# Running bisection threshold moved into PSUM bank 7, GpSimd elementwise work split into smaller instructions, and two routing scalings fused

A Trainium2 kernel in raw Bass, reviewed for correctness before it was run.

## The reference

~~~python
import numpy as np
import jax
import jax.numpy as jnp
def _softmax(x, axis=-1):
    return jax.nn.softmax(x, axis=axis)
def _gelu(x):
    return jax.nn.gelu(x, approximate=True)
def _silu(x):
    return jax.nn.silu(x)
def _sigmoid(x):
    return jax.nn.sigmoid(x)
def _layernorm(x, axis=-1, eps=1e-05):
    m = jnp.mean(x, axis=axis, keepdims=True)
    v = jnp.var(x, axis=axis, keepdims=True)
    return (x - m) / jnp.sqrt(v + eps)
def _scatter_add(tgt, idx, src, axis=0):
    return tgt.at[idx].add(src)
def _segment_sum(src, seg, n):
    return jax.ops.segment_sum(src, seg, n)
kernel_name = 'mk_prb_d1_jaxref_r4_d2ff12'
def setup_inputs(seed: int=0):
    np.random.seed(seed)
    _w = jnp.asarray
    def _L0_attn_setup():
        import jax, jax.numpy as jnp
        import numpy as np
        B, S, E, H = (2, 512, 256, 16)
        D = E // H
        NEG_INF = -1e+30
        def alibi_slopes(n_head):
            return jnp.asarray([2.0 ** (-8.0 * (i + 1) / n_head) for i in range(n_head)], dtype=jnp.float32)
        key = jax.random.key(seed)
        ks = jax.random.split(key, 5)
        scale = 0.02
        return {'x': jax.random.normal(ks[0], (B, S, E), dtype=jnp.float32), 'W_kqv': jax.random.normal(ks[1], (E, 3 * E), dtype=jnp.float32) * scale, 'b_kqv': jnp.zeros((3 * E,), dtype=jnp.float32), 'W_proj': jax.random.normal(ks[2], (E, E), dtype=jnp.float32) * scale, 'b_proj': jnp.zeros((E,), dtype=jnp.float32), 'slopes': alibi_slopes(H)}
    _L0_attn_in = _L0_attn_setup()
    def _L0_ffn_setup():
        import jax, jax.numpy as jnp
        import numpy as np
        key = jax.random.key(seed)
        k0, k1, k2, k3 = jax.random.split(key, 4)
        B, S, D, F, E = (8, 512, 256, 512, 8)
        x = jax.random.normal(k0, (B, S, D), dtype=jnp.float32)
        Wg = jax.random.normal(k1, (D, E), dtype=jnp.float32) * 0.02
        W1 = jax.random.normal(k2, (E, D, F), dtype=jnp.float32) * 0.02
        W2 = jax.random.normal(k3, (E, F, D), dtype=jnp.float32) * 0.02
        return {'x': x, 'Wg': Wg, 'W1': W1, 'W2': W2}
    _L0_ffn_in = _L0_ffn_setup()
    _d = {'L0_attn_x': _L0_attn_in['x'], 'L0_attn_W_kqv': _L0_attn_in['W_kqv'], 'L0_attn_b_kqv': _L0_attn_in['b_kqv'], 'L0_attn_W_proj': _L0_attn_in['W_proj'], 'L0_attn_b_proj': _L0_attn_in['b_proj'], 'L0_attn_slopes': _L0_attn_in['slopes'], 'L0_ffn_Wg': _L0_ffn_in['Wg'], 'L0_ffn_W1': _L0_ffn_in['W1'], 'L0_ffn_W2': _L0_ffn_in['W2']}
    _x0 = _d['L0_attn_x']
    _d['L0_attn_x'] = jax.random.normal(jax.random.fold_in(jax.random.key(seed), 1), (8, 512, 256), dtype=_x0.dtype)
    del _x0
    return _d
def reference(L0_attn_x, L0_attn_W_kqv, L0_attn_b_kqv, L0_attn_W_proj, L0_attn_b_proj, L0_attn_slopes, L0_ffn_Wg, L0_ffn_W1, L0_ffn_W2):
    def _L0_attn_ref(x, W_kqv, b_kqv, W_proj, b_proj, slopes):
        import jax, jax.numpy as jnp
        import numpy as np
        B, S, E, H = (2, 512, 256, 16)
        D = E // H
        NEG_INF = -1e+30
        def alibi_slopes(n_head):
            return jnp.asarray([2.0 ** (-8.0 * (i + 1) / n_head) for i in range(n_head)], dtype=jnp.float32)
        b, s, e = x.shape
        kqv = x @ W_kqv + b_kqv
        k, q, v = jnp.split(kqv, 3, axis=-1)
        k = k.reshape(b, s, H, D)
        q = q.reshape(b, s, H, D)
        v = v.reshape(b, s, H, D)
        attn = jnp.einsum('bqhd,bkhd->bhqk', q, k) * (1.0 / jnp.sqrt(jnp.float32(D)))
        i = jnp.arange(s)[:, None]
        j = jnp.arange(s)[None, :]
        rel = (j - i).astype(jnp.float32)
        bias = slopes[:, None, None] * jnp.tril(rel)
        bias = jnp.where(j > i, NEG_INF, bias)
        attn = jax.nn.softmax(attn + bias[None], axis=-1)
        y = jnp.einsum('bhqk,bkhd->bqhd', attn, v).reshape(b, s, e)
        return y @ W_proj + b_proj
    def _L0_ffn_ref(x, Wg, W1, W2):
        import jax, jax.numpy as jnp
        import numpy as np
        B, S, D = x.shape
        E = Wg.shape[1]
        T = B * S
        cap = max(1, T // E)
        xt = x.reshape(T, D)
        logits = xt @ Wg
        probs = jax.nn.softmax(logits, axis=-1)
        pT = probs.T
        _, top_idx = jax.lax.top_k(pT, cap)
        sel = jnp.zeros((E, T), dtype=bool).at[jnp.arange(E)[:, None], top_idx].set(True)
        masked = jnp.where(sel, pT, -jnp.inf)
        assigned = sel.any(axis=0)
        tok2exp = jnp.where(assigned, jnp.argmax(masked, axis=0), jnp.argmax(pT, axis=0))
        weights = jnp.take_along_axis(probs, tok2exp[:, None], axis=1)[:, 0]
        out = jnp.zeros_like(xt)
        for e in range(E):
            gate = jnp.where(tok2exp == e, weights, 0.0)
            h = jax.nn.gelu(xt @ W1[e], approximate=False) @ W2[e]
            out = out + gate[:, None] * h
        return out.reshape(B, S, D)
    x = L0_attn_x
    xn = _layernorm(x, axis=-1)
    x = x + _L0_attn_ref(xn, L0_attn_W_kqv, L0_attn_b_kqv, L0_attn_W_proj, L0_attn_b_proj, L0_attn_slopes) + _L0_ffn_ref(xn, L0_ffn_Wg, L0_ffn_W1, L0_ffn_W2)
    return x
_drawn_inputs = setup_inputs
def setup_inputs(seed=0):
    import zlib
    import numpy as np
    out = dict(_drawn_inputs(seed))
    spreads = {'L0_attn_b_kqv': (0.0, 0.278), 'L0_attn_b_proj': (0.0, 0.1)}
    factors = {'L0_ffn_Wg': 4.0, 'L0_ffn_W1': 3.803, 'L0_ffn_W2': 3.721, 'L0_attn_slopes': 2.909}
    for name, (base, spread) in spreads.items():
        noise = np.random.default_rng([zlib.crc32(name.encode()), seed]).standard_normal(out[name].shape)
        drawn = base * np.exp(spread * noise) if base else spread * noise
        out[name] = jnp.asarray(drawn.astype(out[name].dtype))
    for name, factor in factors.items():
        out[name] = (out[name] * factor).astype(out[name].dtype)
    return out
~~~

## The kernel before

This version passed the check below.

Parts that the change does not touch are left out, as marked.

~~~python
from contextlib import ExitStack
import concourse.bass as bass
from concourse import mybir
F32, F16, BF16 = mybir.dt.float32, mybir.dt.float16, mybir.dt.bfloat16
I32, U32 = mybir.dt.int32, mybir.dt.uint32
U8 = mybir.dt.uint8
ALU = mybir.AluOpType
ACT = mybir.ActivationFunctionType
AX = mybir.AxisListType.X
P = 128
B, S, E, H, D = 8, 512, 256, 16, 16
T = B * S
NT = T // P
TB = S // P
EC = E // P
X, FF = 8, 512
FC = FF // P
CAP = T // X
SLOTS = 8
AHEAD = 4
OUT_BANKS = (4, 6, 5, 7)
HID_BANKS = (2, 0)
PAIRS = len(HID_BANKS)
HID = 3
ROWS_FIRST = 3
ROWS_EARLY = 4
TILES = NT + X
WORK = TILES - 1
HG = 4
NG = H // HG
NP = H // 2
WS = 256.0
WQ = 16.0
SCORE = 1.0 / (4.0 * WQ * WQ)
POS = 32.0
SHIFT = 32768.0
NEG = -1e30 / SCORE
FAR_Q = -60000.0
EPS = 1e-5
HALF = 64
R_DATA = 3
BLOCKS = 3
ROWS = BLOCKS * D
R_SHIFT = R_DATA + ROWS
R_FREE = R_SHIFT + 2
QROWS = ROWS + 2
FARS = HALF - R_FREE
FAR = -(-S // (2 * FARS + 1))
MID = 256
VW = D + 1
ROW = 2 * E + 4
BITS = 30
ROUTED = 4
SCATTERS = [(5, 2), (5, 3), (6, 0), (6, 1), (6, 2), (6, 3), (7, 0), (7, 1)]
PER_EXPERT = NT // X
FILLS = 10
TURNED = 6 * NG
HALVES = 3
NO_TOKEN = 1 << 20
UNITS = [((0, 3),), ((1, 3),), ((0, 2), (0, 0)), ((1, 2), (1, 0)), ((0, 1), (1, 1))]
NU = len(UNITS)
PIECES = [(0, (0,)), (1, (0,)), (0, (1, 3)), (1, (1, 3)), (None, (2,))]
PARTS = [(c, j) for c in range(2) for j in range(len(PIECES))]
NSJ = len(PARTS)
SLOTS_ROW = NSJ * NG
LEAD = 10
EARLY_C = {1: 0, 3: 1}
EARLY = len(EARLY_C) + TB
MASKED = 7
V_LAST = SLOTS_ROW * (B - 1)
LAST_BANKS = (4, 5, 0, 1, 2, 3)
STEPS = [(0, u) for u in (1, 8, 15, 22, 29, 36)] + [(n, u) for n in range(1, ROUTED) for u in (2, 8, 14)]
at_slot = lambda n, u: (n + u // SLOTS_ROW, u % SLOTS_ROW // NSJ, u % NSJ)
COUNT_AT = {at_slot(n, u): it for it, (n, u) in enumerate(STEPS)}
TOTAL_AT = {at_slot(n, u + 5): it for it, (n, u) in enumerate(STEPS)}
TAKE_AT = {at_slot(n, u + 6): it for it, (n, u) in enumerate(STEPS)}
assert 2 * len(STEPS) == BITS
UNITS_BY = lambda n, u: min((n * SLOTS_ROW + u + LEAD) // 2, NU * NG * (B - 1))
UNITS_AT = lambda n, u: range(UNITS_BY(n, u) if n + u else 0, UNITS_BY(n, u + 1))
TURN = SLOTS_ROW - LEAD + 1
PROJECT = {(2, 7): 0, (2, 9): 1, (3, 4): 2, (3, 7): 3}
RESIDUAL = {(2, 8): 0, (3, 0): 1, (3, 5): 2, (3, 8): 3}
W_AT = (0, 512, 1024, 896)
W_ALL = 1280
PIECES_AT = {3: (0,), 6: (1, 2, 3)}
PIECES_LAST = {5: (0,), 7: (1, 2, 3)}
NQ = 4
def layer(nc, x, w_kqv, b_kqv, w_proj, b_proj, slopes, wg, w1, w2, out):
    x_t = x.rearrange("b (t p) e -> b p t e", p=P)
    qk_d = [nc.dram_tensor(f"{n}_parts", [B, 2, r, NP * S], F16, kind="Internal").ap() for n, r in (("k", ROWS), ("q", QROWS))]
    xa_d = nc.dram_tensor("x_plus_attention", [T, E], F32, kind="Internal").ap()
    ws_d = nc.dram_tensor("expert_parts", [X, P, 2, 2, 1024], F16, kind="Internal").ap()
    xs_d = nc.dram_tensor("sorted_rows", [TILES * P, ROW], F16, kind="Internal").ap()
    xs_words = xs_d.bitcast(I32)
    out_rows = out.rearrange("b s e -> (b s) e")
    xa_t = xa_d.rearrange("(b t p) e -> b p t e", p=P, t=TB)
    with ExitStack() as ctx:
        sb_at = {}
        def sb(name, shape, dt):
            sb_at[name] = -(-nc.sbuf_base // 32) * 32
            return ctx.enter_context(nc.sbuf_tensor(name, shape, dt))
        def sem(name):
            return ctx.enter_context(nc.semaphore(name))
        def sems(name, n=2):
            return [sem(f"{name}{i}") for i in range(n)]
        ps = ctx.enter_context(nc.psum_tensor("ps", [P, 8, 512], F32))
        bank = [ps[:, i, :] for i in range(8)]
        id16 = sb("id16", [P, P], F16)
        idb = sb("idb", [P, P], BF16)
        idf = sb("idf", [P, P], F32)
        ones = sb("ones", [P, P], BF16)
        tri = sb("tri", [P, P], BF16)
        own = sb("own", [P, P], BF16)
        maxmask = sb("maxmask", [P, P], BF16)
        bits = sb("bits", [P, BITS // 2, 3], U32)
        epst = sb("epst", [P, 1], F32)
        tables = sb("tables", [P, 3 * X * NT + TILES * X], F32)
        seg, rank8, lim = (tables[:, i * X * NT:(i + 1) * X * NT].rearrange("p (e t) -> p e t", e=X) for i in range(3))
        sno = tables[:, 3 * X * NT:].rearrange("p (s e) -> p s e", e=X)
        x_last = tables[:, 0:TB * E].rearrange("p (t e) -> p t e", t=TB)
        iot = sb("iot", [P, TILES * X], I32)
        w_h = sb("w_h", [P, EC, 3 * E + X], F16)
        w_l = sb("w_l", [P, EC, 3 * E + X], F16)
        bqk = sb("bqk", [P, 4], F32)
        wp = sb("wp", [P, 2, E], F32)
        bv = sb("bv", [P, 2], F32)
        xb = sb("xb", [P, E], F32)
        sl = sb("sl", [P, 7, H], F32)
        slb = sb("slb", [P, 3, H], F16)
# ... lines 130 to 133 left out
        xnp = sb("xnp", [P, NT, ROW], F16)
        ysb = sb("ysb", [P, 2, S], F32)
        yt = sb("yt", [P, S // 32, 32], F32)
        rec = sb("rec", [P, S // 32], F32)
        rec_wide = sb("rec_wide", [P, S], F32)
        yn_all = sb("yn", [P, 2 + HALVES, S], F32)
        yn, yp = yn_all[:, 0:2], yn_all[:, 2:]
        xr = sb("xr", [P, TB, E], F32)
        mx = sb("mx", [P, 2, 2, NP, TB], F32)
# ... lines 143 to 171 left out
        K_POS, K_ONES = slice(0, 3), slice(32, 34)
        K_FAR, Q_FAR = slice(64, 64 + 2 * FARS), slice(96, 96 + 2 * FARS)
# ... lines 174 to 260 left out
        def hidden(s):
            b = HID_BANKS[s % PAIRS]
            return ps[:, b:b + 2, :].rearrange("p b (f j n) -> p (b f) j n", f=FC // 2, j=2)
        def halves(st, rows):
            return [st[HALF * e + rows.start:HALF * e + rows.stop] for e in range(2)]
        def high_part(q):
            x_, a_, j = q // 2 % X, q // (2 * X), q % 2
            return w2_h[:, x_, j * 512:(j + 1) * 512] if a_ else wq_part[j][0]
# ... lines 269 to 274 left out
        def _(sp):
# ... lines 276 to 283 left out
            sp.dma_start(bv[:, :], b_kqv[2 * E:3 * E].rearrange("(i p) -> p i", p=P),
                         allow_slow_non_contiguous=True).then_inc(cst_in, 16)
            sp.dma_start(xb[:, :], b_proj.partition_broadcast(P)).then_inc(cst_in, 16)
            def constant_rows():
                sp.wait_ge(consts, 1)
                sp.wait_ge(zeros, 4)
                def constants(dst, src):
                    n = dst.shape[0]
                    sp.dma_start(dst, c_rows[src][:, None, :].broadcast_to([n, dst.shape[1], S])).then_inc(rows_in[0], 16)
                for e in range(2):
                    r0 = HALF * e
# ... lines 295 to 323 left out
            for n in range(B):
                if n == 1:
                    sp.wait_ge(const_made, 11)
                    sp.dma_start(qk_d[1][:, :, ROWS:QROWS, :].rearrange("b a r m -> (b a) (r m)"),
                                 empty[0:2 * B, 0:S][:, None, :].broadcast_to([2 * B, 2 * NP, S])).then_inc(zrows_in, 16)
                if n == 2:
                    constant_rows()
# ... lines 331 to 345 left out
            def load_quarter(q):
                x_, a_, j = q // 2 % X, q // (2 * X), q % 2
                after(sp, we_lo, q - 1)
                if a_ == 0:
                    sp.dma_start(wq[j], w1[x_, j * P:(j + 1) * P, :]).then_inc(we_in[j], 16)
                else:
                    sp.dma_start(wq[j].rearrange("p (k f) -> p k f", k=2),
                                 w2[x_, 2 * j * P:2 * (j + 1) * P, :]
                                 .rearrange("(k p) f -> p k f", p=P)).then_inc(we_in[j], 16)
            def store_quarter(q):
                x_, a_, j = q // 2 % X, q // (2 * X), q % 2
                sp.wait_ge(we_lo, q + 1)
                for part in range(a_, 2):
                    sp.dma_start(ws_d[x_, :, part, a_, j * 512:(j + 1) * 512], wq_part[j][part]).then_inc(we_out[j], 16)
            def shift_rows(n):
                sp.wait_ge(c_made, n + 1)
                for e in range(2 if n else 1):
                    shift_half(sp, n, e)
            def pack(G):
                half, r0 = G // 2, HALF * (G % 2)
                sp.wait_ge(y_normal, G + 1)
                if half >= HALVES:
                    sp.wait_ge(pj_made, TB * ((half - HALVES) // 2 + 1))
                for j in range(HG):
                    sp.dma_start(yp[r0 + D * j:r0 + D * (j + 1), half % HALVES, :], yn[32 * j:32 * j + D, G % 2, :]
# ... lines 371 to 455 left out
        def _(pool):
# ... lines 457 to 464 left out
            mark(pool.memset(epst[:, :], EPS))
            pool.sem_inc(const_made, 1)
            for m in (id16, idb, idf):
                pool.affine_select(out=m[:, :], in_=m[:, :], compare_op=ALU.not_equal, fill=1.0, base=0,
                                   pattern=[[-1, P]], channel_multiplier=1).then_inc(const_made, 1)
            def halves_of_rows(n):
                pool.wait_ge(xn_made, n + 1)
                v = xnp[:, n * TB:(n + 1) * TB, :]
                mark(pool.tensor_copy(v[:, :, 0:E], xn))
                pool.tensor_tensor(v[:, :, E:2 * E], xn, v[:, :, 0:E], ALU.subtract).then_inc(xw_made, 1)
            for e in range(2):
                pool.memset(qs[:, 1, e].rearrange("r c n -> r (c n)").bitcast(F32), 0.0).then_inc(zeros, 1)
# ... lines 477 to 480 left out
            step[0] += 3
            mark(pool.memset(maxmask[:, :], 0.0))
            blocks = own[:, :].rearrange("p (e a) -> p e a", e=X)
            mark(pool.affine_select(out=blocks, in_=blocks, compare_op=ALU.is_ge, fill=0.0, base=0,
                                    pattern=[[-P // X, X], [0, P // X]], channel_multiplier=1))
            mark(pool.affine_select(out=blocks, in_=blocks, compare_op=ALU.is_ge, fill=0.0, base=P // X - 1,
                                    pattern=[[P // X, X], [0, P // X]], channel_multiplier=-1))
            pool.affine_select(out=tri[:, :], in_=tri[:, :], compare_op=ALU.is_ge, fill=-1.0, base=-1,
                               pattern=[[1, P]], channel_multiplier=-1).then_inc(const_made, 1)
            pool.affine_select(out=maxmask[:, :], in_=maxmask[:, :], compare_op=ALU.is_ge, fill=NEG, base=0,
                               pattern=[[-1, P]], channel_multiplier=1).then_inc(const_made, 1)
            pool.memset(seg[:, :, :], 1.0).then_inc(const_made, 1)
            for p in range(2):
                pool.memset(vt[:, 4 * p:4 * p + 4].rearrange("p b t h w -> p (b t h) w")[:, :, D:VW], 1.0).then_inc(const_made, 1)
            pool.memset(empty[:, :], 0.0).then_inc(const_made, 1)
            pool.memset(thr[:, :], 0.0).then_inc(const_made, 1)
            halves_of_rows(1)
            mark(pool.iota(posi[K_POS, :], pattern=[[int(POS), S]], base=-MID * int(POS), channel_multiplier=0))
            mark(pool.tensor_copy(c_rows[K_POS, :], posi[K_POS, :]))
            mark(pool.memset(c_rows[K_ONES, :], SHIFT))
            mark(pool.memset(c_rows[K_FAR, :], SHIFT))
            mark(pool.affine_select(out=c_rows[K_FAR, :], in_=c_rows[K_FAR, :], compare_op=ALU.is_ge, fill=0.0, base=-FAR,
                                    pattern=[[1, S]], channel_multiplier=-FAR))
            mark(pool.memset(c_rows[Q_FAR, :], 0.0))
            mark(pool.affine_select(out=c_rows[Q_FAR, :], in_=c_rows[Q_FAR, :], compare_op=ALU.is_ge, fill=FAR_Q, base=-FAR,
                                    pattern=[[1, S]], channel_multiplier=-FAR))
            pool.sem_inc(consts, 1)
            halves_of_rows(2)
            pool.wait_ge(sl_made, 1)
            for e in range(2):
                mark(pool.tensor_copy(qs[0:3, e, 0], sl[0:3, 6, :].rearrange("p (c e) -> p e c", e=2)[:, e][:, :, None]
                                      .broadcast_to([3, NP, S])))
            pool.sem_inc(al_made, 2)
            halves_of_rows(3)
            base = 11
# ... lines 516 to 521 left out
            mark(pool.iota(xnp[:, :, 2 * E:2 * E + 2].bitcast(I32).rearrange("p t a -> p (t a)"), pattern=[[P, NT]], base=0,
                           channel_multiplier=1))
            pool.wait_ge(const_made, base)
            mark(pool.memset(seg[:, :, 0:1], 0.0))
            for k in range(BITS // 2):
                for j in range(3):
                    pool.memset(bits[:, k, j:j + 1], (j + 1) << (BITS - 2 - 2 * k)).then_inc(pool_step, 1)
            step[0] += 3 * BITS // 2
            for k in range(SLOTS):
                pool.memset(place[:, k:k + 1], float(X ** k)).then_inc(pool_step, 1)
            step[0] += SLOTS
            mark(pool.memset(empty[:, 2 * E:2 * E + 2].bitcast(I32), NO_TOKEN))
            pool.sem_inc(consts, 1)
            halves_of_rows(4)
            for n in range(5, B):
                halves_of_rows(n)
            def expert_low(q):
                j = q % 2
                pool.wait_ge(we_hi, q + 1)
                pool.tensor_tensor(wq_part[j][1], wq[j], high_part(q), ALU.subtract).then_inc(we_lo, 1)
            def normalise(G):
                pool.wait_ge(rec_made, G + 1)
                if G >= 2:
                    pool.wait_ge(yp_in[(G - 2) % NG], 16 * HG * ((G - 2) // NG + 1))
                pool.tensor_tensor(yn[:, G % 2, :], ysb[:, G % 2, :], rec_wide[:, :], ALU.mult).then_inc(y_normal, 1)
            def add_bias(n):
                if n < B - 1:
                    pool.wait_ge(xr_in, 16 * (n + 1))
                else:
                    pool.wait_ge(x_last_in, 16)
                rows = xr[:, :, :] if n < B - 1 else x_last
                pool.tensor_tensor(rows, rows, xb[:, None, :].broadcast_to([P, TB, E]), ALU.add).then_inc(xr_made, 1)
            def scatter(t):
                pool.indirect_dma_start(out=xs_words, out_offset=bass.IndirectOffsetOnAxis(ap=pos[:, t:t + 1].bitcast(U32), axis=0),
                                        in_=xnp[:, t, :].bitcast(I32), in_offset=None).then_inc(scattered[t // PER_EXPERT], 16)
            pool.wait_ge(bias_made, 1)
            for q in range(NQ):
                expert_low(q)
            def empty_list(part):
                n_ = TILES // FILLS
                pool.dma_start(xs_words.rearrange("(s p) c -> p s c", p=P)[:, part * n_:(part + 1) * n_, :],
                               empty[:, :].bitcast(I32)[:, None, :].broadcast_to([P, n_, ROW // 2])).then_inc(list_init, 16)
            for n in range(B):
                for g in range(NG):
                    G = NG * n + g
                    for c in range(2):
                        pool.wait_ge(exp_made, NSJ * G + (c + 1) * len(PIECES))
                        h0 = HG * (g % 2) + 2 * c
                        for h in (h0, h0 + 1) if n < MASKED else ():
                            c0 = h * W_ALL if h < 7 else h * W_ALL + P - S
                            v = flat[:, c0:c0 + 3 * S].rearrange("p (t q) -> p t q", q=S)
                            v = v[:, :, 0:P] if h < 7 else v[:, :, S - P:S]
                            pool.affine_select(out=v, in_=v, compare_op=ALU.is_ge, fill=0.0, base=0,
                                               pattern=[[0, 3], [1, P]], channel_multiplier=-1).then_inc(sel_made, 1)
# ... lines 576 to 627 left out
        def _(act):
# ... lines 629 to 637 left out
            for n in (1, 2):
                act.dma_start(xin[n], x_t[n]).then_inc(x_in[n], 16)
            act.wait_ge(const_made, 1)
            act.activation(std[:, 0:1], epst[:, 0:1], ACT.Sqrt, bias=epst[:, 0:1]).then_inc(act_step, 1)
            act.wait_ge(act_step, 1)
            root(0)
            act.wait_ge(w_in, 96)
            for k in range(EC):
                act.activation(w_h[:, k, 0:2 * E].rearrange("p (c d h) -> p c d h", d=D, h=8),
                               wk_f[:, k, 0:2 * E].rearrange("p (c h d) -> p c d h", d=D, h=8),
                               ACT.Copy, scale=WQ).then_inc(w_split, 1)
            act.activation(w_h[:, :, 2 * E:], wk_f[:, :, 2 * E:], ACT.Copy, scale=WS).then_inc(w_split, 1)
            act.activation(bqk[:, :], bqk[:, :], ACT.Copy, scale=WQ).then_inc(act_step, 1)
            act.wait_ge(act_step, 2)
            take_rows(0)
            root(1)
            for n in range(B):
# ... lines 655 to 667 left out
                for t in range(TB):
                    act.wait_ge(v_made, 4 * n + t + 1)
                    vb = bank[6 + t % 2]
                    act.activation(vt[:, n, t, :, 0:D], vb[:, 0:E].rearrange("p (h d) -> p h d", h=H), ACT.Copy, scale=1.0 / WS)
                    act.activation(lg[:, 4 * n + t, :], vb[:, E:E + X], ACT.Copy, scale=1.0 / WS).then_inc(v_used, 1)
            act.wait_ge(lg_made, 1)
            act.activation(pe8[:, :, :], lg[:, :, :], ACT.Exp).then_inc(exp8, 1)
            def expert_high(q):
# ... lines 676 to 678 left out
                act.activation(high_part(q), wq[j], ACT.Copy, scale=WS)
                act.activation(wq[j], wq[j], ACT.Copy, scale=WS).then_inc(we_hi, 1)
            def copy_y(G):
                act.wait_ge(y_made, G + 1)
                after(act, y_normal, G - 1)
                act.activation(ysb[:, G % 2, :], bank[6], ACT.Copy).then_inc(y_copied, 1)
            for q in range(NQ):
                if q == 2:
# ... lines 687 to 689 left out
            for n in range(B):
                for g in range(NG):
                    G = NG * n + g
# ... lines 693 to 718 left out
            def gelu(s):
                q = s % HID
                act.wait_ge(h_summed, s + 1)
                act.activation(hg[:, q, :], hg[:, q, :], ACT.Gelu, scale=1.0 / WS).then_inc(hg_made, 1)
            def high(s):
                q = s % HID
# ... lines 725 to 734 left out
        def _(dve):
# ... lines 736 to 774 left out
            def slope_parts():
                al = slice(0, 3)
                dve.wait_ge(sl_in, 16)
                dve.wait_ge(const_made, 4)
                mark(dve.tensor_scalar(sl[al, 1, :], sl[al, 0, :], 1.0 / (SCORE * POS), None, ALU.mult))
                for r in range(3):
# ... lines 781 to 788 left out
            def row_max(n1, g, k):
# ... lines 790 to 792 left out
                if k == NU - 1:
                    last = dve.tensor_reduce(mx[:, n1 % 2, :, 2 * g:2 * g + 2, 1],
                                             ps[:, 2 * (u % 2):2 * (u % 2) + 2, :].rearrange("p e (c n) -> p e c n", c=2),
                                             AX, ALU.max)
                for c, t in UNITS[k][:0 if k == NU - 1 else None]:
                    w = P * (t + 1)
                    last = dve.tensor_reduce(mx[:, n1 % 2, :, 2 * g + c, t], ps[:, 2 * (u % 2):2 * (u % 2) + 2, c0:c0 + w],
# ... lines 800 to 802 left out
            for n in range(B):
# ... lines 804 to 807 left out
                for c in range(4):
                    dve.wait_ge(hi_made, 4 * n + c + 1)
                    dve.scalar_tensor_tensor(out=pt[n % 2][c][:, 1, :], in0=bank[2 + c], scalar=bqk[:, c:c + 1],
                                             in1=pt[n % 2][c][:, 0, :], op0=ALU.add, op1=ALU.subtract).then_inc(lo_made, 1)
                    if n == B - 1 and c in EARLY_C:
                        row_max(0, EARLY_C[c] // NU, EARLY_C[c] % NU)
                if n < B - 1:
                    dve.wait_ge(t_made, n + 2)
                    after(dve, v_made, 4 * n)
                    dve.tensor_copy(xt[(n + 1) % 2][:, 1].rearrange("p k n -> p (k n)"), bank[1].bitcast(F16)).then_inc(t_used, 1)
                if n == 0:
                    slope_parts()
            for u in range(len(EARLY_C), EARLY):
                row_max(0, u // NU, u % NU)
            dve.wait_ge(v_used, NT)
            dve.wait_ge(consts, 2)
            bc = lambda ap: ap[:, :, None].broadcast_to([P, NT, X])
            mark(dve.tensor_reduce(r32[:, 0, :], lg[:, :, :], AX, ALU.max))
            mark(dve.tensor_tensor(lg[:, :, :], lg[:, :, :], bc(r32[:, 0, :]), ALU.subtract))
            dve.sem_inc(lg_made, 1)
            dve.memset(bank[6], 0.0).then_inc(y_zero, 1)
            dve.wait_ge(bias_made, 1)
            dve.tensor_tensor(xb[:, :], bank[7][:, 0:E], xb[:, :], ALU.add).then_inc(xb_made, 1)
            def make_shift(n1):
                dve.wait_ge(ct_made, n1 + 1)
                if n1 >= 1:
                    dve.wait_ge(c_in[(n1 - 1) % 2], 64 * ((n1 - 1) // 2 + 1))
                v = bank[7][0:HALF, 256:256 + P]
                mark(dve.tensor_scalar(cc[:, 0, :], v, -1.0 / SHIFT, None, ALU.mult))
                dve.scalar_tensor_tensor(out=cc[:, 1, :], in0=v, scalar=-1.0 / SHIFT, in1=cc[:, 0, :],
                                         op0=ALU.mult, op1=ALU.subtract).then_inc(c_made, 1)
            def invert(G):
                dve.wait_ge(y_copied, G + 1)
                if G >= TURNED:
                    dve.wait_ge(y_normal, G)
                mark(dve.transpose(yt[:, :, :].rearrange("p b c -> p (b c)"), ysb[:, G % 2, :]))
                mark(dve.reciprocal(rec[:, :], yt[:, :, D]))
                if G >= TURNED:
                    mark(dve.tensor_tensor(yt[:, :, 0:D], yt[:, :, 0:D], rec[:, :, None].broadcast_to([P, S // 32, D]), ALU.mult))
                    dve.wait_ge(yp_in[(G - 2) % NG], 16 * HG * ((G - 2) // NG + 1))
                    dve.transpose(yn[:, G % 2, :], yt[:, :, :].rearrange("p b c -> p (b c)")).then_inc(y_normal, 1)
                    return
                after(dve, y_normal, G)
                dve.transpose(rec_wide[:, :], rec[:, :, None].broadcast_to([P, S // 32, 32])
                              ).then_inc(rec_made, 1)
            def residual(n, t, src):
                dve.wait_ge(xr_made, n + 1)
                dve.wait_ge(pj_made, TB * n + t + 1)
                dve.tensor_tensor(xr[:, t, :], src, xr[:, t, :], ALU.add).then_inc(xadd_made, 1)
            for u in range(EARLY, NG * NU):
                row_max(0, u // NU, u % NU)
            make_shift(0)
            dve.wait_ge(exp8, 1)
            mark(dve.tensor_reduce(r32[:, 1, :], pe8[:, :, :], AX, ALU.add))
            mark(dve.reciprocal(r32[:, 2, :], r32[:, 1, :]))
            mark(dve.tensor_tensor(pr[:, :, :].rearrange("p e t -> p t e"), pe8[:, :, :], bc(r32[:, 2, :]), ALU.mult))
            dve.sem_inc(pr_made, 1)
            def turn_back():
                dve.wait_ge(prt_made, 1)
                mark(dve.tensor_copy(prt, bank[7][:, 0:256]))
            def bisect_count(it):
                mark(dve.tensor_tensor(cand[:, :].bitcast(U32), thr[:, :].bitcast(U32).broadcast_to([P, 3]), bits[:, it, :],
                                       ALU.bitwise_or))
                with nc.allow_low_precision("counts up to 256 are exact"):
                    for j, marks in enumerate((hit, gtb, third)):
                        last = dve.tensor_scalar(marks[:, :, :], prt_e, cand[:, j:j + 1], None,
                                                 ALU.is_ge, ALU.add, accum_out=cnt1[:, j:j + 1])
                last.then_inc(cnt_made, 1)
            def bisect_take(it):
                dve.wait_ge(tot_made, it + 1)
                mark(dve.tensor_scalar(acc[:, :], bank[7][:, 384:387], float(CAP), None, ALU.is_ge, ALU.add, accum_out=met[:, :]))
                dve.sem_inc(tot_read, 1)
                mark(dve.tensor_scalar(found[:, :], met[:, :], float(1 << (BITS - 2 - 2 * it)), None, ALU.mult))
                mark(dve.tensor_tensor(thr[:, :].bitcast(U32), thr[:, :].bitcast(U32), found[:, :].bitcast(U32), ALU.bitwise_or))
                if it == BITS // 2 - 1:
                    dve.sem_inc(thr_made, 1)
            e8 = lambda ap: ap[:, :, None].broadcast_to([P, X, NT])
            t32 = lambda ap: ap[:, None, :].broadcast_to([P, X, NT])
            by_t = lambda ap: ap[:, :, :].rearrange("p e t -> p t e")
            TT = lambda *a, **k: mark(dve.tensor_tensor(*a, **k))
            def offsets(dst, k):
                dve.wait_ge(rt_pe, k)
                fl = lambda a_: a_[:, :, :].rearrange("p e t -> p (e t)")
                mark(dve.tensor_tensor_scan(fl(dst), fl(seg), bank[7][:, 256:512], 0.0, ALU.mult, ALU.add))
                mark(dve.tensor_copy(r8[:, 2, :], dst[:, :, NT - 1]))
                TT(dst[:, :, :], bank[7][:, 0:256].rearrange("p (e t) -> p e t", e=X), dst[:, :, :], ALU.add)
                dve.sem_inc(marks_read, 1)
            def mark_ties():
                dve.wait_ge(prt_made, 2)
                mark(dve.tensor_copy(thr8[:, :], bank[7][:, 0:P].rearrange("p (e a) -> p e a", e=X)[:, :, 0]))
                TT(gtb[:, :, :], pr[:, :, :], e8(thr8), ALU.is_gt)
                with nc.allow_low_precision("counts up to 32 are exact"):
                    mark(dve.tensor_reduce(cnt[:, :], gtb[:, :, :], AX, ALU.add))
                dve.sem_inc(cnt_made, 1)
                TT(hit[:, :, :], pr[:, :, :], e8(thr8), ALU.is_equal)
            def places_left():
                dve.wait_ge(tot_made, BITS // 2 + 1)
                mark(dve.tensor_scalar(r8[:, 0, :], bank[7][:, 384:384 + X], -1.0, float(CAP), ALU.mult, ALU.add))
                dve.sem_inc(rt_dve, 1)
            def pick():
                offsets(rr[0], 1)
                TT(rr[0][:, :, :], rr[0][:, :, :], e8(r8[:, 0, :]), ALU.is_lt)
                TT(rr[0][:, :, :], rr[0][:, :, :], hit[:, :, :], ALU.mult)
                TT(rr[0][:, :, :], rr[0][:, :, :], gtb[:, :, :], ALU.max)
            def rank():
                mark(dve.tensor_reduce(r32[:, 0, :], by_t(rr[0]), AX, ALU.max))
                TT(rr[0][:, :, :], rr[0][:, :, :], t32(r32[:, 0, :]), ALU.is_ge)
                TT(rr[1][:, :, :], rr[0][:, :, :], pr[:, :, :], ALU.mult)
                mark(dve.scalar_tensor_tensor(out=rr[1][:, :, :], in0=rr[0][:, :, :], scalar=-1.0, in1=rr[1][:, :, :],
                                              op0=ALU.add, op1=ALU.add))
                mark(dve.tensor_reduce(r32[:, 1, :], by_t(rr[1]), AX, ALU.max))
                TT(rr[1][:, :, :], rr[1][:, :, :], t32(r32[:, 1, :]), ALU.is_equal)
            def choose():
                TT(rr[1][:, :, :], rr[1][:, :, :], rank8[:, :, :], ALU.mult)
                mark(dve.tensor_reduce(r32[:, 2, :], by_t(rr[1]), AX, ALU.max))
                TT(hit[:, :, :], rr[1][:, :, :], t32(r32[:, 2, :]), ALU.is_equal)
                dve.sem_inc(rt_dve, 1)
            def weigh():
                TT(rr[1][:, :, :], hit[:, :, :], pr[:, :, :], ALU.mult)
                mark(dve.tensor_reduce(r32[:, 3, :], by_t(rr[1]), AX, ALU.max))
                mark(dve.tensor_scalar(r32[:, 3, :], r32[:, 3, :], 1.0 / WS, None, ALU.mult))
                offsets(rr[0], 2)
            def lay_tiles():
                TT(rr[1][:, :, :], e8(r8[:, 2, :]), lim[:, :, :], ALU.is_gt)
                mark(dve.tensor_reduce(r8[:, 3, :], rr[1][:, :, :], AX, ALU.add))
                mark(dve.memset(r8[:, 0, :], 1.0))
                mark(dve.tensor_tensor_scan(r8[:, 4, :], r8[:, 0, :], r8[:, 3, :], 0.0, ALU.mult, ALU.add))
                TT(r8[:, 5, :], r8[:, 4, :], r8[:, 3, :], ALU.subtract)
                mark(dve.tensor_scalar(r8[:, 5, :], r8[:, 5, :], float(P), None, ALU.mult))
            def place_tokens():
                TT(rr[0][:, :, :], rr[0][:, :, :], e8(r8[:, 5, :]), ALU.add)
                TT(rr[0][:, :, :], rr[0][:, :, :], hit[:, :, :], ALU.mult)
                mark(dve.tensor_reduce(r32[:, 4, :], by_t(rr[0]), AX, ALU.add))
                mark(dve.tensor_copy(pos[:, :], r32[:, 4, :]))
                mark(dve.tensor_copy(xnp[:, :, 2 * E + 2:].bitcast(F32).rearrange("p t a -> p (t a)"), r32[:, 3, :]))
                dve.sem_inc(pos_made, 1)
            def list_experts():
                dve.wait_ge(list_init, 16 * FILLS)
                TT(ecmp[:, :, :], r8[:, 4, :][:, None, :].broadcast_to([P, TILES, X]), sno[:, :, :], ALU.is_le)
                mark(dve.tensor_reduce(eidf[:, :], ecmp[:, :, :], AX, ALU.add))
                mark(dve.tensor_scalar(eidf[:, :], eidf[:, :], float(X - 1), None, ALU.min))
                groups = lambda ap: ap.rearrange("p (a s) -> p a s", s=SLOTS)
                TT(groups(eidf[:, :]), groups(eidf[:, :]), place[:, None, :].broadcast_to([P, TILES // SLOTS, SLOTS]),
                   ALU.mult)
                mark(dve.tensor_reduce(r8[:, 0, 0:TILES // SLOTS], groups(eidf[:, :]), AX, ALU.add))
                mark(dve.tensor_copy(codes[:, :], r8[:, 0, 0:TILES // SLOTS]))
                dve.sem_inc(pos_made, 1)
            R = ROUTED
            routing = {(R, 0, 2): mark_ties, (R, 0, 6): places_left, (R, 1, 0): pick, (R, 2, 2): rank, (R, 3, 2): choose,
# ... lines 957 to 977 left out
            def sum_up(s):
                q = s % HID
                dve.wait_ge(cross_out, s + 1)
                v = hg[:, q, :].rearrange("p (f n) -> p f n", f=FC)
                dve.tensor_tensor(v, hidden(s)[:, :, 0, :], v, ALU.add).then_inc(h_summed, 1)
            def low(s):
                q = s % HID
                dve.wait_ge(hh_made, s + 1)
                dve.tensor_tensor(hh[:, q, 1, :], hg[:, q, :], hh[:, q, 0, :], ALU.subtract).then_inc(hl_made, 1)
            def combine(s, k, q):
                dve.wait_ge(o_made, s + 1)
                dve.wait_ge(xg_in[q], k * 16 + 16)
                after(dve, ob_out[q], k * 16)
                dve.scalar_tensor_tensor(out=ob[:, q, :], in0=bank[OUT_BANKS[q % len(OUT_BANKS)]][:, 0:E],
                                         scalar=token[:, q, 1:2].bitcast(F32), in1=xg[:, q, :],
                                         op0=ALU.mult, op1=ALU.add).then_inc(ob_made, 1)
            invert(NG * B - 2)
            invert(NG * B - 1)
            dve.wait_ge(xr_made, B)
            for j in range(2):
                dve.wait_ge(pj_made, TB * (B - 1) + 2 * j + 2)
                v = x_last[:, 2 * j:2 * j + 2, :]
                dve.tensor_tensor(v, bank[7 - 2 * j].rearrange("p (t e) -> p t e", t=2), v, ALU.add).then_inc(xadd_made, 2)
            sum_up(0)
            sum_up(1)
# ... lines 1003 to 1012 left out
        def _(pe):
            pe.wait_ge(const_made, 4)
            def six(out, lhs, rhs):
                terms = [(0, 0), (0, 1), (1, 0)]
# ... lines 1017 to 1050 left out
            def early_unit(u):
                if u == 0:
# ... lines 1053 to 1055 left out
                    pe.wait_ge(rows_in[2], 16)
                    pe.wait_ge(const_made, 11)
                if u == 1:
                    pe.wait_ge(lo_made, 4 * (B - 1) + 2)
                max_unit(0, u // NU, u % NU)
            W = (w_h, w_l)
# ... lines 1062 to 1132 left out
            def project(n, t, halves_, dst, begin=True):
# ... lines 1134 to 1138 left out
                if halves_[-1] == 1:
                    last.then_inc(pj_made, 1)
            def total(it):
                pe.wait_ge(cnt_made, it + 1)
                pe.matmul(bank[7][:, 384:387], own[:, :], cnt1[:, :], start=True, stop=True).then_inc(tot_made, 1)
            def over_limit():
                pe.wait_ge(cnt_made, BITS // 2 + 1)
                pe.matmul(bank[7][:, 384:384 + X], ones[:, :], cnt[:, :], start=True, stop=True).then_inc(tot_made, 1)
            def turn_chances():
# ... lines 1148 to 1152 left out
            def turn_limits():
                pe.wait_ge(thr_made, 1)
                pe.transpose(bank[7][:, 0:P], thr[:, 0:1].broadcast_to([P, P]), idf[:, :]).then_inc(prt_made, 1)
            for u in range(EARLY, NG * NU):
                max_unit(0, u // NU, u % NU)
# ... lines 1158 to 1168 left out
            for n in range(B):
                for g in range(NG):
                    G = NG * n + g
# ... lines 1172 to 1253 left out
            def last_strip(G):
                pe.wait_ge(y_normal, G + 1)
                for t in range(TB):
                    last = pe.matmul(last_dst(t), yn[:, G % 2, t * P:(t + 1) * P], wp_wide[:, G % 2, :],
# ... lines 1258 to 1288 left out
_INS = ['L0_attn_x', 'L0_attn_W_kqv', 'L0_attn_b_kqv', 'L0_attn_W_proj', 'L0_attn_b_proj', 'L0_attn_slopes',
        'L0_ffn_Wg', 'L0_ffn_W1', 'L0_ffn_W2']
def kernel(**inputs):
# ... lines 1292 to 1297 left out
    for name in _INS:
        a = _np.ascontiguousarray(inputs[name])
        arrays[f"in_{name}_dram"] = a
        args.append(nc.dram_tensor(f"in_{name}_dram", a.shape, _mybir.dt.from_np(a.dtype), kind="ExternalInput").ap())
    args.append(nc.dram_tensor("out_0_dram", (B, S, E), _mybir.dt.float32, kind="ExternalOutput").ap())
# ... lines 1303 to 1306 left out
~~~

## The change

The change aims to reduce contention for the SBUF port shared by VectorE and GpSimd. The running threshold of the expert-capacity bisection lives in one spare column of PSUM bank 7, so each threshold OR has at most one SBUF input. Only the final threshold goes back to SBUF, for the transpose that follows. Long GpSimd `tensor_tensor` operations are cut into halves or per-tile pieces. The 1/WS and 128× scalings are folded into neighbouring `scalar_tensor_tensor` instructions to save two VectorE operations.

~~~diff
--- before.py
+++ after.py
@@ -104,8 +104,9 @@
         def sems(name, n=2):
             return [sem(f"{name}{i}") for i in range(n)]
         ps = ctx.enter_context(nc.psum_tensor("ps", [P, 8, 512], F32))
         bank = [ps[:, i, :] for i in range(8)]
+        thr_ps = bank[7][:, 400:401]
         id16 = sb("id16", [P, P], F16)
         idb = sb("idb", [P, P], BF16)
         idf = sb("idf", [P, P], F32)
         ones = sb("ones", [P, P], BF16)
@@ -492,9 +493,9 @@
             pool.memset(seg[:, :, :], 1.0).then_inc(const_made, 1)
             for p in range(2):
                 pool.memset(vt[:, 4 * p:4 * p + 4].rearrange("p b t h w -> p (b t h) w")[:, :, D:VW], 1.0).then_inc(const_made, 1)
             pool.memset(empty[:, :], 0.0).then_inc(const_made, 1)
-            pool.memset(thr[:, :], 0.0).then_inc(const_made, 1)
+            pool.sem_inc(const_made, 1)
             halves_of_rows(1)
             mark(pool.iota(posi[K_POS, :], pattern=[[int(POS), S]], base=-MID * int(POS), channel_multiplier=0))
             mark(pool.tensor_copy(c_rows[K_POS, :], posi[K_POS, :]))
             mark(pool.memset(c_rows[K_ONES, :], SHIFT))
@@ -537,21 +538,27 @@
                 halves_of_rows(n)
             def expert_low(q):
                 j = q % 2
                 pool.wait_ge(we_hi, q + 1)
-                pool.tensor_tensor(wq_part[j][1], wq[j], high_part(q), ALU.subtract).then_inc(we_lo, 1)
+                for half in (slice(0, 256), slice(256, 512)):
+                    last = pool.tensor_tensor(wq_part[j][1][:, half], wq[j][:, half], high_part(q)[:, half], ALU.subtract)
+                last.then_inc(we_lo, 1)
             def normalise(G):
                 pool.wait_ge(rec_made, G + 1)
                 if G >= 2:
                     pool.wait_ge(yp_in[(G - 2) % NG], 16 * HG * ((G - 2) // NG + 1))
-                pool.tensor_tensor(yn[:, G % 2, :], ysb[:, G % 2, :], rec_wide[:, :], ALU.mult).then_inc(y_normal, 1)
+                for half in (slice(0, S // 2), slice(S // 2, S)):
+                    last = pool.tensor_tensor(yn[:, G % 2, half], ysb[:, G % 2, half], rec_wide[:, half], ALU.mult)
+                last.then_inc(y_normal, 1)
             def add_bias(n):
                 if n < B - 1:
                     pool.wait_ge(xr_in, 16 * (n + 1))
                 else:
                     pool.wait_ge(x_last_in, 16)
                 rows = xr[:, :, :] if n < B - 1 else x_last
-                pool.tensor_tensor(rows, rows, xb[:, None, :].broadcast_to([P, TB, E]), ALU.add).then_inc(xr_made, 1)
+                for t in range(TB):
+                    last = pool.tensor_tensor(rows[:, t, :], rows[:, t, :], xb[:, :], ALU.add)
+                last.then_inc(xr_made, 1)
             def scatter(t):
                 pool.indirect_dma_start(out=xs_words, out_offset=bass.IndirectOffsetOnAxis(ap=pos[:, t:t + 1].bitcast(U32), axis=0),
                                         in_=xnp[:, t, :].bitcast(I32), in_offset=None).then_inc(scattered[t // PER_EXPERT], 16)
             pool.wait_ge(bias_made, 1)
@@ -825,8 +832,9 @@
             mark(dve.tensor_reduce(r32[:, 0, :], lg[:, :, :], AX, ALU.max))
             mark(dve.tensor_tensor(lg[:, :, :], lg[:, :, :], bc(r32[:, 0, :]), ALU.subtract))
             dve.sem_inc(lg_made, 1)
             dve.memset(bank[6], 0.0).then_inc(y_zero, 1)
+            mark(dve.memset(thr_ps, 0.0))
             dve.wait_ge(bias_made, 1)
             dve.tensor_tensor(xb[:, :], bank[7][:, 0:E], xb[:, :], ALU.add).then_inc(xb_made, 1)
             def make_shift(n1):
                 dve.wait_ge(ct_made, n1 + 1)
@@ -865,9 +873,9 @@
             def turn_back():
                 dve.wait_ge(prt_made, 1)
                 mark(dve.tensor_copy(prt, bank[7][:, 0:256]))
             def bisect_count(it):
-                mark(dve.tensor_tensor(cand[:, :].bitcast(U32), thr[:, :].bitcast(U32).broadcast_to([P, 3]), bits[:, it, :],
+                mark(dve.tensor_tensor(cand[:, :].bitcast(U32), thr_ps.bitcast(U32).broadcast_to([P, 3]), bits[:, it, :],
                                        ALU.bitwise_or))
                 with nc.allow_low_precision("counts up to 256 are exact"):
                     for j, marks in enumerate((hit, gtb, third)):
                         last = dve.tensor_scalar(marks[:, :, :], prt_e, cand[:, j:j + 1], None,
@@ -877,9 +885,10 @@
                 dve.wait_ge(tot_made, it + 1)
                 mark(dve.tensor_scalar(acc[:, :], bank[7][:, 384:387], float(CAP), None, ALU.is_ge, ALU.add, accum_out=met[:, :]))
                 dve.sem_inc(tot_read, 1)
                 mark(dve.tensor_scalar(found[:, :], met[:, :], float(1 << (BITS - 2 - 2 * it)), None, ALU.mult))
-                mark(dve.tensor_tensor(thr[:, :].bitcast(U32), thr[:, :].bitcast(U32), found[:, :].bitcast(U32), ALU.bitwise_or))
+                to = thr[:, :] if it == BITS // 2 - 1 else thr_ps
+                mark(dve.tensor_tensor(to.bitcast(U32), thr_ps.bitcast(U32), found[:, :].bitcast(U32), ALU.bitwise_or))
                 if it == BITS // 2 - 1:
                     dve.sem_inc(thr_made, 1)
             e8 = lambda ap: ap[:, :, None].broadcast_to([P, X, NT])
             t32 = lambda ap: ap[:, None, :].broadcast_to([P, X, NT])
@@ -922,21 +931,21 @@
                 mark(dve.tensor_reduce(r32[:, 2, :], by_t(rr[1]), AX, ALU.max))
                 TT(hit[:, :, :], rr[1][:, :, :], t32(r32[:, 2, :]), ALU.is_equal)
                 dve.sem_inc(rt_dve, 1)
             def weigh():
-                TT(rr[1][:, :, :], hit[:, :, :], pr[:, :, :], ALU.mult)
+                mark(dve.scalar_tensor_tensor(out=rr[1][:, :, :], in0=hit[:, :, :], scalar=1.0 / WS, in1=pr[:, :, :],
+                                              op0=ALU.mult, op1=ALU.mult))
                 mark(dve.tensor_reduce(r32[:, 3, :], by_t(rr[1]), AX, ALU.max))
-                mark(dve.tensor_scalar(r32[:, 3, :], r32[:, 3, :], 1.0 / WS, None, ALU.mult))
                 offsets(rr[0], 2)
             def lay_tiles():
                 TT(rr[1][:, :, :], e8(r8[:, 2, :]), lim[:, :, :], ALU.is_gt)
                 mark(dve.tensor_reduce(r8[:, 3, :], rr[1][:, :, :], AX, ALU.add))
                 mark(dve.memset(r8[:, 0, :], 1.0))
                 mark(dve.tensor_tensor_scan(r8[:, 4, :], r8[:, 0, :], r8[:, 3, :], 0.0, ALU.mult, ALU.add))
                 TT(r8[:, 5, :], r8[:, 4, :], r8[:, 3, :], ALU.subtract)
-                mark(dve.tensor_scalar(r8[:, 5, :], r8[:, 5, :], float(P), None, ALU.mult))
             def place_tokens():
-                TT(rr[0][:, :, :], rr[0][:, :, :], e8(r8[:, 5, :]), ALU.add)
+                mark(dve.scalar_tensor_tensor(out=rr[0][:, :, :], in0=e8(r8[:, 5, :]), scalar=float(P), in1=rr[0][:, :, :],
+                                              op0=ALU.mult, op1=ALU.add))
                 TT(rr[0][:, :, :], rr[0][:, :, :], hit[:, :, :], ALU.mult)
                 mark(dve.tensor_reduce(r32[:, 4, :], by_t(rr[0]), AX, ALU.add))
                 mark(dve.tensor_copy(pos[:, :], r32[:, 4, :]))
                 mark(dve.tensor_copy(xnp[:, :, 2 * E + 2:].bitcast(F32).rearrange("p t a -> p (t a)"), r32[:, 3, :]))
~~~

## The check

The check is the build for the chip, then a run in the instruction-level simulator with its race detector on. The run must end, and the outputs must be finite and agree with the reference within bounds. The ways it can end:

A. it passes
B. a data race: two accesses to the same memory (SBUF, PSUM or DRAM) that nothing orders, a PSUM bank conflict among them
C. a semaphore race: a wait that different increments can meet, or an increment or clear that is not ordered with a wait and can change what the wait sees
D. deadlock or hang: instructions wait on each other for ever, whether the build finds the cycle, the simulator stops, or the run times out
E. NaN or inf turns up in an output or on the way
F. wrong values: finite, but they differ from the reference by more than the check allows
G. a read of memory that was never written or still holds another tile's data, or an access out of bounds
H. the build refuses the kernel: no space, an operand or instruction that the hardware rules do not allow, or a check of the builder such as low-precision accumulation
I. the chip stops the program with an error

## The review, before the run

**Bank 7 (least trust).** `thr_ps = bank[7][:, 400:401]` joins a bank that PE keeps writing. In the code shown, PE or its readers use columns 0:256 (bias, chances, limits), 256:384 (shift), 384:387 (`total`) and 384:392 (`over_limit`), and, after the bisection, all of `bank[7]` (the `x_last` addition). `offsets` reads 256:512 only after the bisection. Column 400 therefore appears free, and `start=True` on neighbours clears written-bits but not data, so the value should survive. The destination of `project` is hidden, but the layout suggests 0:256.

Disjoint columns are not enough. The Trainium skill (PSUM — Partial Sum Buffer) says two engines in the same bank and quadrant collide even at different columns. The old code appears to respect this. `dve.sem_inc(tot_read, 1)` is not needed for the bytes of 384:387, because `total(it+1)` already waits on `cnt_made`. It makes sense only as protection of the whole bank.

*Initial clear.* The order on DVE is `wait_ge(v_used, NT)`, two ops on `lg`, `memset(bank[6])`, `mark(dve.memset(thr_ps, 0.0))`, and only then `dve.wait_ge(bias_made, 1)`. PE's bias matmul writes `bank[7][:, 0:E]` on all partitions and then raises `bias_made`. It needs bank 7 free of the last V tile, which `v_used` gives, so both sides start from the same event. The new `mark` orders only DVE against itself. `row_max` 2 to 5 come before the clear, and `row_max(EARLY)` comes after the bias wait, so the max-unit chain gives no edge either. Unless a hidden line makes the bias matmul wait for the clear, nothing orders the two writes. One line lower the clear would be safe.

*Inside the loop.* `tot_read` is still raised before the OR that reads and writes `thr_ps`, and `bisect_count` reads it again later. PE code is unchanged.
- For n = 1..3 the last take is slot 20 and the first projection slot 27. If PE reuses the max banks after `row_max` of two units before, unit 18 at slot 27 needs unit 16 from slot 23, which orders it.
- For n = 0, count 4 is in slot 29 and the turn seems to be at slot 31. The last `row_max` for that turn (unit 19) is also in slot 29. Safety depends on the hidden order inside that slot.
- `total` against the threshold is safe: `cnt_made` follows the read, and the next take waits on `tot_made`.

**Semaphore `const_made`.** Increments 5 to 10 come from tri, maxmask, seg, two vt memsets and `empty`; the bare `pool.sem_inc(const_made, 1)` keeps the total at 11. It is not behind a `mark`, so it may fire before `empty` completes. The visible waits are 1, 4 and 11 (`base` starts at 11). A wait for 11 still needs every increment, and earlier marked operations protect 4. Only a hidden wait between 5 and 10 would suffer.

**GpSimd splits.** `expert_low` halves cover 512 columns, `normalise` halves cover S = 512, and `add_bias` covers four rows of E. Each increments once, on the last instruction, so totals are unchanged. The pieces are disjoint and complete in issue order on each core. Readers still wait on `we_lo`, `y_normal` and `xr_made`.

**Numerics.** `hit * (1/256) * pr` is an exact power-of-two scaling. `r8[:,5]*128 + rr[0]` equals the old pair for these small integers. No visible line other than `place_tokens` reads `r8[:, 5, :]` after the change.

**Build rules and uninitialised reads.** PSUM writes are F32 or U32, 4 bytes wide. Each DVE op has one PSUM input, and all start at partition 0. `thr` is now first written on the last take (it = 14), and `thr_made` orders `turn_limits` after it. `thr_ps` is cleared before the first count.

Chances: A 0.37, B 0.48, C 0.05, D 0.02, E 0.01, F 0.03, G 0.01, H 0.02, I 0.01.

Forecast: B

## The result

The version failed with a data race.

~~~text
PsumBankConflict: PSUM bank conflict (core 0): DVE WRITE(ps) and the earlier PE WRITE(ps) both use PSUM bank 7, partitions 0-31, and nothing orders them: the earlier instruction is PE instruction #544 and engine DVE is only synchronized with PE instructions through #542. Two engines may not access one 2048-byte PSUM bank within the same 32-partition quadrant at the same time, reads included and whether or not their bytes overlap (here partitions 0-127 on PE and 0-127 on DVE): the bank is one single-ported RAM per partition and the hardware does not arbitrate. On trn2 the NEFF runs to completion and NRT reports TRAINIUM_NC_ERROR_TYPE_PSUM_COLLISION (NRT_EXEC_COMPLETED_WITH_ERR, code 1004), a colliding read can return corrupted data and a colliding Activation or DVE write is mostly dropped; measured for every pairing of a PE write, an Activation read or write and a DVE read or write in one block, clean across quadrants and across banks. Order the two with a semaphore wait, or put them on different banks. (neuron-cc's scheduler fences such pairs, in a pass concourse does not run; Tile serializes the accesses to each PSUM bank.)
Prior Instruction I-5820 :  PE Matmult out=[dt.float32@ps_set+3584:[[4096, 128], [1, 256]]] in=[dt.float32@wp_set+256:[[512, 128], [1, 256]], dt.float32@bv_set+1:[[2, 128], [0, 128]]] start_tensor_calc=False stop_tensor_calc=True tile_size=(128, 128) tile_position=(0, 0)  update:S[bias_made]++1
Current Instruction I-3823 : DVE Memset out=[dt.float32@ps_set+3984:[[4096, 128], [1, 1]]] mode=Const constant=0  update:S[dve_step]++1
~~~

## The repair

A later version passed the same check. Against the failing version:

~~~diff
--- before.py
+++ after.py
@@ -99,19 +99,18 @@
         def sb(name, shape, dt):
             sb_at[name] = -(-nc.sbuf_base // 32) * 32
             return ctx.enter_context(nc.sbuf_tensor(name, shape, dt))
         def sem(name):
             return ctx.enter_context(nc.semaphore(name))
         def sems(name, n=2):
             return [sem(f"{name}{i}") for i in range(n)]
         ps = ctx.enter_context(nc.psum_tensor("ps", [P, 8, 512], F32))
         bank = [ps[:, i, :] for i in range(8)]
-        thr_ps = bank[7][:, 400:401]
         id16 = sb("id16", [P, P], F16)
         idb = sb("idb", [P, P], BF16)
         idf = sb("idf", [P, P], F32)
         ones = sb("ones", [P, P], BF16)
         tri = sb("tri", [P, P], BF16)
         own = sb("own", [P, P], BF16)
         maxmask = sb("maxmask", [P, P], BF16)
         bits = sb("bits", [P, BITS // 2, 3], U32)
         epst = sb("epst", [P, 1], F32)
@@ -488,19 +487,19 @@
                                     pattern=[[P // X, X], [0, P // X]], channel_multiplier=-1))
             pool.affine_select(out=tri[:, :], in_=tri[:, :], compare_op=ALU.is_ge, fill=-1.0, base=-1,
                                pattern=[[1, P]], channel_multiplier=-1).then_inc(const_made, 1)
             pool.affine_select(out=maxmask[:, :], in_=maxmask[:, :], compare_op=ALU.is_ge, fill=NEG, base=0,
                                pattern=[[-1, P]], channel_multiplier=1).then_inc(const_made, 1)
             pool.memset(seg[:, :, :], 1.0).then_inc(const_made, 1)
             for p in range(2):
                 pool.memset(vt[:, 4 * p:4 * p + 4].rearrange("p b t h w -> p (b t h) w")[:, :, D:VW], 1.0).then_inc(const_made, 1)
             pool.memset(empty[:, :], 0.0).then_inc(const_made, 1)
-            pool.sem_inc(const_made, 1)
+            pool.memset(thr[:, :], 0.0).then_inc(const_made, 1)
             halves_of_rows(1)
             mark(pool.iota(posi[K_POS, :], pattern=[[int(POS), S]], base=-MID * int(POS), channel_multiplier=0))
             mark(pool.tensor_copy(c_rows[K_POS, :], posi[K_POS, :]))
             mark(pool.memset(c_rows[K_ONES, :], SHIFT))
             mark(pool.memset(c_rows[K_FAR, :], SHIFT))
             mark(pool.affine_select(out=c_rows[K_FAR, :], in_=c_rows[K_FAR, :], compare_op=ALU.is_ge, fill=0.0, base=-FAR,
                                     pattern=[[1, S]], channel_multiplier=-FAR))
             mark(pool.memset(c_rows[Q_FAR, :], 0.0))
             mark(pool.affine_select(out=c_rows[Q_FAR, :], in_=c_rows[Q_FAR, :], compare_op=ALU.is_ge, fill=FAR_Q, base=-FAR,
@@ -827,19 +826,18 @@
             for u in range(len(EARLY_C), EARLY):
                 row_max(0, u // NU, u % NU)
             dve.wait_ge(v_used, NT)
             dve.wait_ge(consts, 2)
             bc = lambda ap: ap[:, :, None].broadcast_to([P, NT, X])
             mark(dve.tensor_reduce(r32[:, 0, :], lg[:, :, :], AX, ALU.max))
             mark(dve.tensor_tensor(lg[:, :, :], lg[:, :, :], bc(r32[:, 0, :]), ALU.subtract))
             dve.sem_inc(lg_made, 1)
             dve.memset(bank[6], 0.0).then_inc(y_zero, 1)
-            mark(dve.memset(thr_ps, 0.0))
             dve.wait_ge(bias_made, 1)
             dve.tensor_tensor(xb[:, :], bank[7][:, 0:E], xb[:, :], ALU.add).then_inc(xb_made, 1)
             def make_shift(n1):
                 dve.wait_ge(ct_made, n1 + 1)
                 if n1 >= 1:
                     dve.wait_ge(c_in[(n1 - 1) % 2], 64 * ((n1 - 1) // 2 + 1))
                 v = bank[7][0:HALF, 256:256 + P]
                 mark(dve.tensor_scalar(cc[:, 0, :], v, -1.0 / SHIFT, None, ALU.mult))
                 dve.scalar_tensor_tensor(out=cc[:, 1, :], in0=v, scalar=-1.0 / SHIFT, in1=cc[:, 0, :],
@@ -868,32 +866,31 @@
             dve.wait_ge(exp8, 1)
             mark(dve.tensor_reduce(r32[:, 1, :], pe8[:, :, :], AX, ALU.add))
             mark(dve.reciprocal(r32[:, 2, :], r32[:, 1, :]))
             mark(dve.tensor_tensor(pr[:, :, :].rearrange("p e t -> p t e"), pe8[:, :, :], bc(r32[:, 2, :]), ALU.mult))
             dve.sem_inc(pr_made, 1)
             def turn_back():
                 dve.wait_ge(prt_made, 1)
                 mark(dve.tensor_copy(prt, bank[7][:, 0:256]))
             def bisect_count(it):
-                mark(dve.tensor_tensor(cand[:, :].bitcast(U32), thr_ps.bitcast(U32).broadcast_to([P, 3]), bits[:, it, :],
+                mark(dve.tensor_tensor(cand[:, :].bitcast(U32), thr[:, :].bitcast(U32).broadcast_to([P, 3]), bits[:, it, :],
                                        ALU.bitwise_or))
                 with nc.allow_low_precision("counts up to 256 are exact"):
                     for j, marks in enumerate((hit, gtb, third)):
                         last = dve.tensor_scalar(marks[:, :, :], prt_e, cand[:, j:j + 1], None,
                                                  ALU.is_ge, ALU.add, accum_out=cnt1[:, j:j + 1])
                 last.then_inc(cnt_made, 1)
             def bisect_take(it):
                 dve.wait_ge(tot_made, it + 1)
                 mark(dve.tensor_scalar(acc[:, :], bank[7][:, 384:387], float(CAP), None, ALU.is_ge, ALU.add, accum_out=met[:, :]))
                 dve.sem_inc(tot_read, 1)
                 mark(dve.tensor_scalar(found[:, :], met[:, :], float(1 << (BITS - 2 - 2 * it)), None, ALU.mult))
-                to = thr[:, :] if it == BITS // 2 - 1 else thr_ps
-                mark(dve.tensor_tensor(to.bitcast(U32), thr_ps.bitcast(U32), found[:, :].bitcast(U32), ALU.bitwise_or))
+                mark(dve.tensor_tensor(thr[:, :].bitcast(U32), thr[:, :].bitcast(U32), found[:, :].bitcast(U32), ALU.bitwise_or))
                 if it == BITS // 2 - 1:
                     dve.sem_inc(thr_made, 1)
             e8 = lambda ap: ap[:, :, None].broadcast_to([P, X, NT])
             t32 = lambda ap: ap[:, None, :].broadcast_to([P, X, NT])
             by_t = lambda ap: ap[:, :, :].rearrange("p e t -> p t e")
             TT = lambda *a, **k: mark(dve.tensor_tensor(*a, **k))
             def offsets(dst, k):
                 dve.wait_ge(rt_pe, k)
                 fl = lambda a_: a_[:, :, :].rearrange("p e t -> p (e t)")
~~~

## Which parts matter

Each of these was run through the same check:

- only the part of the repair at lines 497 to 497 (from `pool.sem_inc(const_made, 1)`) of the failing version: failed with a data race, as before
- only the part of the repair at lines 836 to 836 (from `mark(dve.memset(thr_ps, 0.0))`) of the failing version: read memory that it had not written, or went out of bounds ("RuntimeError: Attempt to read data for psum tensor ps (id: 1) accessed memory that's uninitialized")
- only the part of the repair at lines 877 to 877 (from `mark(dve.tensor_tensor(cand[:, :].bitcast(U32), thr_ps.bitcast(U32).br`) of the failing version: failed with a data race, as before
- only the part of the repair at lines 889 to 890 (from `to = thr[:, :] if it == BITS // 2 - 1 else thr_ps`) of the failing version: failed with a data race, as before
- the repair without its part at lines 108 to 108 (from `thr_ps = bank[7][:, 400:401]`) of the failing version: passed the check
- the repair without its part at lines 497 to 497 (from `pool.sem_inc(const_made, 1)`) of the failing version: read memory that it had not written, or went out of bounds ("RuntimeError: Attempt to read data for sbuf tensor thr (id: 43) accessed memory that's uninitialized")

## Why

**The fault.** The change puts the running threshold in a column of a PSUM bank that PE also writes: `thr_ps = bank[7][:, 400:401]`. It then clears that column on DVE above the wait for PE's write to that bank:

`dve.memset(bank[6], 0.0).then_inc(y_zero, 1)`
`mark(dve.memset(thr_ps, 0.0))`
`dve.wait_ge(bias_made, 1)`

Both addresses in the message check out. Bank 7 begins at element 7 × 512 = 3584, so the PE output `ps_set+3584` with 256 columns is `bank[7][:, 0:E]`. The DVE output `ps_set+3984` is 3584 + 400, which is `thr_ps`. The bytes are disjoint, but the bank and all 128 partitions are shared, and the checker's rule is per bank and 32-partition quadrant.

**The missing order.** The PE matmul in the message, #544, carries `update:S[bias_made]++1`. DVE waits for `bias_made` only after the clear.

The waits before the clear, among them `dve.wait_ge(v_used, NT)` and `dve.wait_ge(consts, 2)`, synchronise DVE with PE only through #542. The semaphore on the clear is `dve_step`, raised after the write, so it cannot hold the clear back. The reverse order is missing too: the tool finds nothing that makes PE wait for the clear. The two writes may therefore coincide.

Before the change, DVE's first access to bank 7 in this stretch was the `xb` addition that reads `bank[7][:, 0:E]`. It stands after the `bias_made` wait and was ordered.

**What the repair does.** It takes the threshold out of PSUM. `thr` in SBUF again holds the running value, and DVE no longer clears anything in bank 7.

- Removing only `mark(dve.memset(thr_ps, 0.0))` ends the reported race. The run then stops on an uninitialised read of `ps`, which fits `bisect_count` reading a `thr_ps` that nothing cleared. That deletion removes the race, but alone it leaves no starting value.
- Restoring only the Pool memset of `thr`, only the `bisect_count` operand, or only the `bisect_take` operand fails with a data race as before. None of these touches the early clear.
- The repair without its Pool memset reads uninitialised `thr`. With the threshold back in SBUF, that memset supplies the zero which the bare `pool.sem_inc(const_made, 1)` did not.
- The repair without deleting the alias `thr_ps = bank[7][:, 400:401]` passes. A name that no instruction uses does no harm.

The whole repair cures the fault, because the unordered access is gone.

**What has nothing to do with it.** The split Pool operations in `expert_low`, `normalise` and `add_bias`, and the fused scalings in `weigh` and `place_tokens`, are in the failing version. The repair does not touch them, and the later version passes.

**What is not settled.** A smaller change would keep `thr_ps` and move the clear below `dve.wait_ge(bias_made, 1)`, before the `xb` addition (not run). That would order it behind #544.

Whether the bisection's later reads and writes of `thr_ps` are ordered against PE's other writes to bank 7 is not shown. `dve.sem_inc(tot_read, 1)` still precedes the OR that touches `thr_ps`. No run got past the first use of `thr_ps`, so a second conflict there remains possible.

## On a chip

Yes, if the two writes overlap in time: the Trainium skill (PSUM — Partial Sum Buffer) says that such a pair raises a collision error even at disjoint columns, and that the DVE write is mostly dropped. The run would end with status 1004, and where the clear is lost the bisection would start from whatever bits column 400 held (the last point is read from the code, not run).

## The review in hindsight

The review forecast B and placed the fault on the right instruction. The deciding step was to set disjoint columns aside ("Disjoint columns are not enough"), then to list DVE's order up to `bias_made` and observe that "The new `mark` orders only DVE against itself." It also checked that the neighbouring `row_max` calls give no edge, and allowed for a hidden wait that could still have saved the code. The tool's message confirms that there is none.

One sentence is firmer than its support: "One line lower the clear would be safe." That placement orders the clear behind the bias matmul, but PE's next write to bank 7 is not printed and the variant was not run. The suspicion about the loop was neither confirmed nor refuted, because no run with the threshold in PSUM got past the first use of `thr_ps`.

## What to carry to other kernels

When a value moves from SBUF into a spare PSUM column, treat every access to it as an access to the whole bank in those quadrants. List all instructions of the other engines on that bank and find a semaphore edge to each, the initial clear included. A semaphore raised by the new instruction does not order it behind anything, so look at which waits stand above it in the code, and at whether the other engine waits for that semaphore. When a racing initialiser is deleted, make sure something else still writes the first value.
